# A change to a kernel

A Trainium2 kernel in raw Bass. Each change is traced through the code before it is run; then its result is given, and at the end why.

## The inputs

From the reference program:

~~~python
kernel_name = 'mk_lm_tower_d1_tok_ids1024_r4_0fcf2e'
~~~

The reference program's inputs, by name, type and shape:

~~~text
x: int32 [8, 512]
L0_tok_emb: float32 [8000, 256]
L0_attn_Wk: float32 [256, 1024]
L0_attn_Wv: float32 [256, 1024]
L0_attn_Wo: float32 [1024, 256]
L0_attn_gate: float32 [16, 2]
L0_attn_freqs: float32 [16, 64]
L0_ffn_w1: float32 [1024, 256]
L0_ffn_conv_w: float32 [1024, 1, 3]
L0_ffn_conv_b: float32 [1024]
L0_ffn_w2: float32 [256, 1024]
~~~

## The kernel

This version passes the check below. Parts that the changes do not touch are left out, as marked.

~~~python
from contextlib import ExitStack
import numpy as np
import concourse.bass as bass
from concourse import mybir
F32 = mybir.dt.float32
F16 = mybir.dt.float16
I32 = mybir.dt.int32
U32 = mybir.dt.uint32
ALU = mybir.AluOpType
ACT = mybir.ActivationFunctionType
AX = mybir.AxisListType
P = 128
SEQS, T, D, C = 8, 512, 256, 1024
VOCAB = 8000
TT = T // P
CT = C // P
DT = D // P
ROWS = SEQS * TT
GROUPS = 4
GC = CT // GROUPS
ROUND = 1.5 * 2.0**23
UNIT = 64.0
ROUND_UNIT = ROUND * UNIT
TURN = 2.0 * np.pi
PHASE = 10.0
KEY_SCALE = float(np.float32(PHASE * UNIT / TURN))
SIN_SCALE = float(np.nextafter(np.float32(TURN / UNIT), np.float32(0)))
TURN_HI = np.floor(TURN * 2**12) / 2**12
TURN_LO = float(np.float32(TURN - TURN_HI))
INV_TURN = float(np.float32(1 / TURN))
PI_DOWN = float(np.nextafter(np.float32(np.pi), np.float32(0)))
HALF_PI = float(np.float32(np.pi / 2))
Q16 = 1536.0
LN_EPS = 1e-5
QUANT_EPS = 1e-5
UP = {3: (0, 1, 2), 4: (3, 4, 5), 5: (6, 7, None)}
def up_tiles(j, ffn):
    return UP.get(j, (None,) * 3) if ffn else (None,) * 3
def upto(b, j, per=CT):
    return b * per + (j + 1)
def wait_for(eng, sem, count):
    if isinstance(count, int) and count <= 0:
        return
    eng.wait_ge(sem, count)
def build(nc, tokens, emb, w_key, w_value, w_out, small, w_up, w_down, shape_consts, out):
    with ExitStack() as ctx:
        def sb(name, shape, dt=F32):
            return ctx.enter_context(nc.sbuf_tensor(name, shape, dt))
        def ps(name, shape, dt=F32):
            return ctx.enter_context(nc.psum_tensor(name, shape, dt))
        def sem(name):
            return ctx.enter_context(nc.semaphore(name))
# ... lines 53 to 59 left out
        bias = smalls[:, 6 * CT:7 * CT]
# ... lines 61 to 65 left out
        down_w = sb("down_w", [P, CT, D], F16)
        ident = sb("ident", [P, P])
        ident16 = sb("ident16", [P, P], F16)
# ... lines 69 to 72 left out
        minus_q16 = sb("minus_q16", [1, P], F16)
        down_colsum = sb("down_colsum", [1, D], F16)
# ... lines 75 to 88 left out
        h2 = sb("h2", [P, TT, D])
        x_norm = sb("x_norm", [P, TT, D])
        x_parts = sb("x_parts", [P, 2, DT, T], F16)
        xq_parts = sb("xq_parts", [P, 2, DT, T], F16)
# ... lines 93 to 97 left out
        rot = sb("rot", [P, 4, T])
        att = [sb(f"att{i}", [P, T]) for i in range(2)]
        hid = sb("hid", [P, CT, T])
        hid_q = [sb(f"hid_q{i}", [P, C], F16) for i in range(2)]
        hid_qt = [sb(f"hid_qt{i}", [P, CT, P], F16) for i in range(2)]
# ... lines 103 to 105 left out
        hmax = sb("hmax", [P, TT])
        h_unscale = sb("h_unscale", [P, TT])
        h_scale = sb("h_scale", [P, TT])
        out_scale = sb("out_scale", [P, TT])
# ... lines 110 to 116 left out
        down_stage = mem_flat[1][:, 0:CT * D]
        pos_row = h2[:, 0:2, :].rearrange("p a d -> p (a d)")
        angles = [rotor[:, g * GC:(g + 1) * GC, 0, :] for g in range(GROUPS)]
        turns = [hid[:, g * GC:(g + 1) * GC, :] for g in range(GROUPS)]
        uv_ps = ps("uv_ps", [P, 2 * T])
        u_ps, v_ps = uv_ps[:, 0:T], uv_ps[:, T:2 * T]
        o_ps = ps("o_ps", [P, TT, D])
        turn_ps = ps("turn_ps", [P, 2 * T])
        hp = [ps(f"hp{i}", [P, T]) for i in range(2)]
        qt_ps = hp[0][:, :].bitcast(F16)
        down_ps = hp[1][:, 0:D]
        idx_in, key_in, value_in, out_w_in = sem("idx_in"), sem("key_in"), sem("value_in"), sem("out_w_in")
        up_in, down_in, small_in = sem("up_in"), sem("down_in"), sem("small_in")
        encoded = [sem("encoded_first"), sem("encoded_second"), sem("encoded_others")]
        gathered = [sem("gathered_first"), sem("gathered_second"), sem("gathered_others")]
        consts_set, idents_cleared, idents_set = sem("consts_set"), sem("idents_cleared"), sem("idents_set")
        pos_set, pos_ready, angle_ready, turns_rounded, turns_ready = (
            sem("pos_set"), sem("pos_ready"), sem("angle_ready"), sem("turns_rounded"), sem("turns_ready"))
        angle_step, rotor_abs, rotor_ready = sem("angle_step"), sem("rotor_abs"), sem("rotor_ready")
        key_hi, value_hi, weights_split = sem("key_hi"), sem("value_hi"), sem("weights_split")
# ... lines 137 to 145 left out
        scanned, filled, post_ready, pair_ready, att_ready, out_done = (
            sem("scanned"), sem("filled"), sem("post_ready"), sem("pair_ready"), sem("att_ready"), sem("out_done"))
        h2_ready, stats2_ready, norm2_ready, rstd2_step = (
            sem("h2_ready"), sem("stats2_ready"), sem("norm2_ready"), sem("rstd2_step"))
        x2_ready, quant_step, xq_ready, xqt_ready, xq_hi, xq_rest, xq_lo = (
            sem("x2_ready"), sem("quant_step"), sem("xq_ready"), sem("xqt_ready"), sem("xq_hi"), sem("xq_rest"),
            sem("xq_lo"))
        up_ready, mid_ready, left_ready, conv_ready, hid_ready = (
            sem("up_ready"), sem("mid_ready"), sem("left_ready"), sem("conv_ready"), sem("hid_ready"))
        ht_ready, hscale_step, outscale_ready, hq_ready, qt_ready, qt_copied, down_ready, y_ready = (
            sem("ht_ready"), sem("hscale_step"), sem("outscale_ready"), sem("hq_ready"), sem("qt_ready"),
            sem("qt_copied"), sem("down_ready"), sem("y_ready"))
        stored = sem("stored")
        def h_tile(b, i, n=1):
            return h[:, bass.ds((b * TT + i) * D, n * D)]
        block = ctx.enter_context(nc.Block())
        @block.sync
        def _(sp):
            sp.dma_start(idx[:, :], tokens).then_inc(idx_in, 16)
            sp.dma_start(smalls[:, :], small).then_inc(small_in, 16)
            encoding = shape_consts[:, 0:TT * D]
            sp.dma_start(h_tile(0, 0, TT), encoding).then_inc(encoded[0], 16)
            sp.dma_start(up_stage, w_up).then_inc(up_in, 16)
            sp.wait_ge(gathered[0], 16 * TT)
            sp.dma_start(h_tile(1, 0, TT), encoding).then_inc(encoded[1], 16)
            sp.dma_start(key_stage, w_key).then_inc(key_in, 16)
            sp.dma_start(h[:, 2 * TT * D:].rearrange("p (b x) -> p b x", b=SEQS - 2),
                         encoding.rearrange("p (b x) -> p b x", b=1).broadcast_to([P, SEQS - 2, TT * D])
                         ).then_inc(encoded[2], 16)
            sp.dma_start(down_stage, w_down).then_inc(down_in, 16)
            sp.dma_start(value_stage, w_value).then_inc(value_in, 16)
            sp.dma_start(inv_sqrt[:, :], shape_consts[:, TT * D:]).then_inc(out_w_in, 16)
            sp.dma_start(out_w[:, :, :].rearrange("p c d -> p (c d)"), w_out).then_inc(out_w_in, 16)
            def store(b):
                wait_for(sp, y_ready, upto(b, TT - 1, TT))
                sp.dma_start(out[:, bass.ds(b * TT * D, TT * D)], h_tile(b, 0, TT)).then_inc(stored, 16)
            with sp.Fori(0, SEQS) as b:
                store(b)
            sp.wait_ge(stored, 16 * SEQS)
        @block.gpsimd
        def _(pool):
            pool.memset(ident[:, :], 0.0).then_inc(idents_cleared, 1)
            pool.memset(ident16[:, :], 0.0).then_inc(idents_cleared, 1)
            pool.memset(minus_ident[:, :], 0.0).then_inc(idents_cleared, 1)
            pool.memset(minus_ident16[:, :], 0.0).then_inc(idents_cleared, 1)
            pool.iota(hid[:, CT - 1, :].bitcast(I32), pattern=[[1, T]], base=0, channel_multiplier=0).then_inc(pos_set, 1)
            def gather(b):
                part = min(b, 2)
                if b <= 2:
                    pool.wait_ge(encoded[part], 16)
                for i in range(b * TT, (b + 1) * TT):
                    pool.indirect_dma_start(
                        out=h[:, i * D:(i + 1) * D], out_offset=None, in_=emb,
                        in_offset=bass.IndirectOffsetOnAxis(ap=idx[:, i:i + 1].bitcast(U32), axis=0),
                        bounds_check=VOCAB - 1, oob_is_err=True, compute_op=ALU.add).then_inc(gathered[part], 16)
            def rsqrt(norm, rstd, step, base):
                shifted, result = rstd[:, 0, :], rstd[:, 1, :]
                pool.tensor_tensor(shifted, norm[:, :, 1], c_eps[:, :], ALU.add).then_inc(step, 1)
                wait_for(pool, step, base + 1)
                pool.tensor_tensor(result, shifted, c_minus_half[:, :], ALU.pow).then_inc(step, 1)
            def scales(norm, rstd, offset, step, base):
                rsqrt(norm, rstd, step, base)
                minus_mean, result = offset[:, 0, :], offset[:, 1, :]
                pool.tensor_tensor(minus_mean, norm[:, :, 0], c_minus_one[:, :], ALU.mult).then_inc(step, 1)
                wait_for(pool, step, base + 3)
                pool.tensor_tensor(result, minus_mean, rstd[:, 1, :], ALU.mult).then_inc(step, 1)
            def norm1_scales(b):
                wait_for(pool, norm1_ready, b + 1)
                wait_for(pool, x_ready, b)
                scales(norm1, rstd1, offset1, rstd1_step, b * 4)
            def norm2_scales(p):
                wait_for(pool, norm2_ready, p + 1)
                scales(norm2, rstd2, offset2, rstd2_step, p * 4)
# ... lines 219 to 228 left out
            def fill(b, j):
                wait_for(pool, scanned, upto(b, j))
                m, q = mem[j % 2], prod[j % 2]
                pool.tensor_tensor(m[:, :, 1:T + 1:2], m[:, :, 0:T:2], q[:, :, 0:T:2], ALU.add).then_inc(filled, 1)
            def add_parts(b, j):
                wait_for(pool, post_ready, upto(b, j))
                pool.tensor_tensor(rot[:, 0:2, :], rot[:, 0:2, :], rot[:, 2:4, :], ALU.add).then_inc(pair_ready, 1)
                wait_for(pool, pair_ready, upto(b, j))
                wait_for(pool, out_done, upto(b, j - 2))
                pool.tensor_tensor(att[j % 2][:, :], rot[:, 0, :], rot[:, 1, :], ALU.add).then_inc(att_ready, 1)
            def sequence(b, ffn, more):
                for j in range(CT):
                    if ffn and j == 0:
                        add_parts(b - 1, CT - 1)
                    fill(b, j)
                    if ffn and j == 1:
                        norm2_scales(b - 1)
                    if more and j == 1:
                        norm1_scales(b + 1)
                    if j > 0:
                        add_parts(b, j - 1)
            sequence(0, False, True)
            with pool.Fori(1, SEQS - 1) as b:
                sequence(b, True, True)
            sequence(SEQS - 1, True, False)
            add_parts(SEQS - 1, CT - 1)
            norm2_scales(SEQS - 1)
        @block.scalar
        def _(act):
            act.preload_act_table_set("silu_and_others")
            act.wait_ge(pos_set, 1)
            act.activation(pos_row[:, :], hid[:, CT - 1, :].bitcast(I32), ACT.Copy).then_inc(pos_ready, 1)
            act.wait_ge(small_in, 16)
            act.wait_ge(pos_ready, 1)
            for g in range(GROUPS):
# ... lines 264 to 266 left out
                act.wait_ge(angle_ready, g + 1)
                act.activation(turns[g], angles[g], ACT.Copy, scale=INV_TURN, bias=ROUND).then_inc(turns_rounded, 1)
                act.wait_ge(turns_rounded, g + 1)
                act.activation(turns[g], turns[g], ACT.Copy, bias=-ROUND).then_inc(turns_ready, 1)
            act.wait_ge(key_in, 16)
            act.activation(key_w[:, 0, :, :].rearrange("p k c -> p (k c)"), key_stage, ACT.Copy,
                           scale=KEY_SCALE).then_inc(key_hi, 1)
            def turns_again(g):
                act.wait_ge(angle_step, 2 * (g + 1))
                act.activation(turns[g], angles[g], ACT.Copy, scale=INV_TURN, bias=ROUND).then_inc(turns_rounded, 1)
                act.wait_ge(turns_rounded, GROUPS + g + 1)
                act.activation(turns[g], turns[g], ACT.Copy, bias=-ROUND).then_inc(turns_ready, 1)
            act.wait_ge(zeros_set, 1)
            def rotor_trig(g):
                act.wait_ge(angle_step, 2 * GROUPS + 2 * (g + 1))
                act.activation(turns[g], angles[g], ACT.Abs).then_inc(rotor_abs, 1)
                act.activation(rotor[:, g * GC:(g + 1) * GC, 1, :], angles[g], ACT.Sin).then_inc(rotor_abs, 1)
                act.wait_ge(rotor_abs, 2 * g + 2)
                act.activation(angles[g], turns[g], ACT.Sin, bias=half_pi[:, :], scale=-1.0).then_inc(rotor_ready, 1)
            def normalise(b):
                for i in range(TT):
                    x = act.activation(x_norm[:, i, :], h_tile(b, i), ACT.Identity, scale=rstd1[:, 1, i:i + 1],
                                       bias=offset1[:, 1, i:i + 1])
                x.then_inc(x_ready, 1)
            def split_high(b, k):
                wait_for(act, xt_ready, upto(b, k, DT))
                if k == 0:
                    wait_for(act, v_ready, upto(b, -1))
                act.activation(x_parts[:, 0, k, :], uv_ps[:, k * T:(k + 1) * T], ACT.Copy).then_inc(x_hi, 1)
            def split_low(b, k):
                wait_for(act, x_rest, upto(b, k, DT))
                act.activation(x_parts[:, 1, k, :], uv_ps[:, k * T:(k + 1) * T], ACT.Copy).then_inc(x_lo, 1)
            def normalise2(p):
                wait_for(act, rstd2_step, (p + 1) * 4)
                for i in range(TT):
                    x = act.activation(x_norm[:, i, :], h2[:, i, :], ACT.Identity, scale=rstd2[:, 1, i:i + 1],
                                       bias=offset2[:, 1, i:i + 1])
                x.then_inc(x2_ready, 1)
            def round_x(p):
                wait_for(act, quant_step, p * 4 + 3)
                for i in range(TT):
                    x = act.activation(x_norm[:, i, :], x_norm[:, i, :], ACT.Copy, scale=x_scale[:, i:i + 1], bias=ROUND)
                x.then_inc(quant_step, 1)
            def split_xq_high(p):
                wait_for(act, xqt_ready, p + 1)
                act.activation(xq_parts[:, 0, :, :].rearrange("p k t -> p (k t)"), turn_ps[:, :], ACT.Copy).then_inc(xq_hi, 1)
            def split_xq_low(p):
                wait_for(act, xq_rest, p + 1)
                act.activation(xq_parts[:, 1, :, :].rearrange("p k t -> p (k t)"), turn_ps[:, :], ACT.Copy).then_inc(xq_lo, 1)
            def round_phase(b, j):
                wait_for(act, u_ready, upto(b, j))
                wait_for(act, whole_ready, upto(b, j - 1))
                act.activation(rounded[:, :], u_ps[:, :], ACT.Copy, bias=ROUND_UNIT).then_inc(round_ready, 1)
                wait_for(act, round_ready, upto(b, j))
                wait_for(act, frac_ready, upto(b, j - 1))
                act.activation(whole[:, :], rounded[:, :], ACT.Copy, bias=-ROUND_UNIT).then_inc(whole_ready, 1)
            def trig(b, j):
                k = key[j % 4]
                wait_for(act, post_ready, upto(b, j - 4))
                wait_for(act, frac_ready, upto(b, j))
                act.activation(k[:, 0, 1:T + 1], u_ps[:, :], ACT.Abs).then_inc(abs_ready, 1)
                act.activation(k[:, 1, 1:T + 1], u_ps[:, :], ACT.Sin, scale=SIN_SCALE)
                wait_for(act, abs_ready, upto(b, j))
                act.activation(k[:, 0, 1:T + 1], k[:, 0, 1:T + 1], ACT.Sin, bias=half_pi[:, :],
                               scale=-SIN_SCALE).then_inc(trig_ready, 1)
            def conv_mid(p, i):
                wait_for(act, up_ready, upto(p, i))
                act.activation(hid[:, i, :], hp[i % 2][:, :], ACT.Copy, scale=taps[:, 3 * i + 1:3 * i + 2]).then_inc(mid_ready, 1)
            def silu(p, i):
                wait_for(act, conv_ready, upto(p, i))
                act.activation(hid[:, i, :], hid[:, i, :], ACT.Silu, bias=bias[:, i:i + 1]).then_inc(hid_ready, 1)
            def quantise(p, i):
                wait_for(act, hscale_step, upto(p, i, TT) * 3)
                if i >= 2:
                    wait_for(act, qt_ready, upto(p, i - 2, TT))
                act.activation(hid_q[i % 2][:, :], turn_ps[:, :], ACT.Copy, bias=Q16,
                               scale=h_scale[:, i:i + 1]).then_inc(hq_ready, 1)
            def copy_qt(p, i):
                wait_for(act, qt_ready, upto(p, i, TT))
                if i >= 2:
                    wait_for(act, down_ready, upto(p, i - 2, TT))
                act.activation(hid_qt[i % 2][:, :, :].rearrange("p c t -> p (c t)"), qt_ps, ACT.Copy).then_inc(qt_copied, 1)
            def sequence(b, ffn, more):
                p = b - 1
                for j in range(CT):
                    first, second, third = up_tiles(j, ffn)
                    before_third = up_tiles(j - 1, ffn)[2]
                    next_first = up_tiles(j + 1, ffn)[0]
                    if ffn and j == 6:
                        copy_qt(p, 0)
                        quantise(p, 1)
                    if more and j == 3:
                        wait_for(act, rstd1_step, (b + 2) * 4)
                    if j < CT - 1:
                        round_phase(b, j + 1)
                        if ffn and j == 2:
                            round_x(p)
                        if before_third is not None:
                            silu(p, before_third)
                        if second is not None:
                            conv_mid(p, second)
                        trig(b, j + 1)
                        if ffn and j == 2:
                            split_xq_high(p)
                            split_xq_low(p)
                    elif more:
                        split_high(b + 1, 0)
                        if ffn:
                            copy_qt(p, 2)
                        split_low(b + 1, 0)
                        split_high(b + 1, 1)
                        split_low(b + 1, 1)
                        if ffn:
                            quantise(p, 3)
                        round_phase(b + 1, 0)
                        if ffn:
                            copy_qt(p, 3)
                        trig(b + 1, 0)
                    else:
                        copy_qt(p, 2)
                        quantise(p, 3)
                        copy_qt(p, 3)
                    if first is not None:
                        silu(p, first)
                    if third is not None:
                        conv_mid(p, third)
                    if second is not None:
                        silu(p, second)
                    if not ffn and j in (0, 2, 4):
                        rotor_trig(j // 2 + 1)
                    if more and j == 3:
                        normalise(b + 1)
                    if ffn and j == 1:
                        normalise2(p)
                    if next_first is not None:
                        conv_mid(p, next_first)
                    if ffn and j == 5:
                        quantise(p, 0)
                    if ffn and j == 6:
                        copy_qt(p, 1)
                        quantise(p, 2)
# ... lines 408 to 423 left out
            act.wait_ge(colsum_ready, 1)
            act.activation(down_colsum[:, :], hp[1][0:1, 0:D], ACT.Copy).then_inc(colsum_set, 1)
            sequence(0, False, True)
            with act.Fori(1, SEQS - 1) as b:
                sequence(b, True, True)
            sequence(SEQS - 1, True, False)
            last = SEQS - 1
            normalise2(last)
            round_x(last)
            split_xq_high(last)
            split_xq_low(last)
            for i in range(CT):
                conv_mid(last, i)
                if i:
                    silu(last, i - 1)
            silu(last, CT - 1)
            quantise(last, 0)
            for i in range(TT):
                copy_qt(last, i)
                if i < TT - 1:
                    quantise(last, i + 1)
        @block.tensor
        def _(pe):
            pe.wait_ge(zeros_set, 1)
            pe.wait_ge(abs_summed, 2)
            pe.matmul(hp[0][:, 0:2], ones[:, :], abs_sum[:, :], start=True, stop=True).then_inc(abs_total, 1)
            pe.wait_ge(idents_set, 4)
            def turn_half(dest, k):
                for i in range(TT):
                    tr = pe.matmul(dest[:, k * T + i * P:k * T + (i + 1) * P], x_norm[:, i, k * P:(k + 1) * P],
                                   ident[:, :], is_transpose=True, start=i == 0, stop=False, skip_group_check=True)
                return tr
            def take_off(dest, parts, k):
                return pe.matmul(dest[:, k * T:(k + 1) * T], minus_ident16[:, :], parts[:, 0, k, :], start=False,
                                 stop=True, skip_group_check=True)
            def turn_tokens(b, k):
                if k == 0:
                    wait_for(pe, x_ready, b + 1)
                    wait_for(pe, trig_ready, upto(b, -1))
                else:
                    wait_for(pe, prod_ready, upto(b, -1))
                turn_half(uv_ps, k).then_inc(xt_ready, 1)
            def take_off_high(b, k):
                wait_for(pe, x_hi, upto(b, k, DT))
                take_off(uv_ps, x_parts, k).then_inc(x_rest, 1)
            def project(ps_tile, weights, j, signal, more=False):
                n = 0
                for w, x in ((0, 0), (1, 0), (0, 1)):
                    for k in range(DT):
                        mm = pe.matmul(ps_tile[:, :], weights[:, w, k, j * P:(j + 1) * P], x_parts[:, x, k, :],
                                       start=n == 0, stop=n == 3 * DT - 1 and not more,
                                       skip_group_check=more)
                        n += 1
                mm.then_inc(signal, 1)
            def project_key(b, j):
                if j == 0:
                    wait_for(pe, x_lo, upto(b, -1, DT) + DT)
                wait_for(pe, trig_ready, upto(b, j - 1))
                project(u_ps, key_w, j, u_ready, more=True)
            def project_value(b, j):
                wait_for(pe, prod_ready, upto(b, j - 1))
                project(v_ps, value_w, j, v_ready)
            def drop_turns(b, j):
                wait_for(pe, whole_ready, upto(b, j))
                pe.matmul(u_ps[:, :], minus_ident[:, :], whole[:, :], start=False, stop=True,
                          skip_group_check=True).then_inc(frac_ready, 1)
            def project_out(b, j):
                wait_for(pe, att_ready, upto(b, j))
                if j == 0:
                    wait_for(pe, h2_ready, b)
                for i in range(TT):
                    mm = pe.matmul(o_ps[:, i, :], att[j % 2][:, i * P:(i + 1) * P], out_w[:, j, :],
                                   start=j == 0 and i % 2 == 0, stop=j == CT - 1, skip_group_check=True)
                mm.then_inc(out_done, 1)
            def turn_xq(p):
                wait_for(pe, xq_ready, p + 1)
                turn_half(turn_ps, 0)
                turn_half(turn_ps, 1).then_inc(xqt_ready, 1)
            def take_off_xq(p):
                wait_for(pe, xq_hi, p + 1)
                take_off(turn_ps, xq_parts, 0)
                take_off(turn_ps, xq_parts, 1).then_inc(xq_rest, 1)
            def up(p, i):
                if i == 0:
                    wait_for(pe, xq_lo, p + 1)
                if i >= 2:
                    wait_for(pe, conv_ready, upto(p, i - 2))
                for x in range(2):
                    for k in range(DT):
                        mm = pe.matmul(hp[i % 2][:, :], up_w[:, k, i * P:(i + 1) * P], xq_parts[:, x, k, :],
                                       start=x == 0 and k == 0, stop=x == 1 and k == DT - 1)
                mm.then_inc(up_ready, 1)
            def turn_hid(p, i):
                if i == 0:
                    wait_for(pe, hid_ready, upto(p, CT - 1))
                else:
                    wait_for(pe, hq_ready, upto(p, i - 1, TT))
                for c in range(CT):
                    tr = pe.transpose(turn_ps[:, c * P:(c + 1) * P], hid[:, c, i * P:(i + 1) * P], ident[:, :])
                tr.then_inc(ht_ready, 1)
            def turn_q(p, i):
                wait_for(pe, hq_ready, upto(p, i, TT))
                if i:
                    wait_for(pe, qt_copied, upto(p, i - 1, TT))
                for c in range(CT):
                    tr = pe.transpose(qt_ps[:, c * P:(c + 1) * P], hid_q[i % 2][:, c * P:(c + 1) * P], ident16[:, :])
                tr.then_inc(qt_ready, 1)
            def down(p, i):
                wait_for(pe, qt_copied, upto(p, i, TT))
                if i == 0:
                    wait_for(pe, conv_ready, upto(p, CT - 1))
                else:
                    wait_for(pe, y_ready, upto(p, i - 1, TT))
                for c in range(CT):
                    pe.matmul(down_ps, hid_qt[i % 2][:, c, :], down_w[:, c, :], start=c == 0, stop=False)
                pe.matmul(down_ps, minus_q16[:, :], down_colsum[:, :], start=False, stop=True).then_inc(down_ready, 1)
            def sequence(b, ffn, more):
                p = b - 1
                for j in range(CT):
                    _, second, third = up_tiles(j, ffn)
                    next_first = up_tiles(j + 1, ffn)[0]
                    if ffn and j == 6:
                        turn_hid(p, 1)
                        turn_q(p, 0)
                    if j < CT - 1:
                        project_key(b, j + 1)
                        if second is not None:
                            up(p, second)
                        if ffn and j == 1:
                            project_out(p, CT - 1)
                        project_value(b, j + 1)
                        if ffn and j == 6:
                            down(p, 0)
                        drop_turns(b, j + 1)
                        if ffn and j == 2:
                            turn_xq(p)
                            take_off_xq(p)
                    else:
                        if ffn:
                            turn_hid(p, 3)
                        if more:
                            turn_tokens(b + 1, 0)
                        if ffn:
                            turn_q(p, 2)
                        if more:
                            take_off_high(b + 1, 0)
                            turn_tokens(b + 1, 1)
                            take_off_high(b + 1, 1)
                        if ffn:
                            down(p, 2)
                        if more:
                            project_key(b + 1, 0)
                        if ffn:
                            turn_q(p, 3)
                        if more:
                            project_value(b + 1, 0)
                            drop_turns(b + 1, 0)
                        if ffn:
                            down(p, 3)
                    if third is not None:
                        up(p, third)
                    if ffn and j == 6:
                        turn_hid(p, 2)
                        turn_q(p, 1)
                    if ffn and j == 5:
                        turn_hid(p, 0)
                    if j >= 2:
                        project_out(b, j - 2)
                    elif ffn and j == 0:
                        project_out(p, CT - 2)
                    if next_first is not None:
                        up(p, next_first)
                    if ffn and j == 6:
                        down(p, 1)
# ... lines 598 to 606 left out
            for c in range(CT):
                mm = pe.matmul(hp[1][0:1, 0:D], ones16[:, :], down_w[:, c, :], start=c == 0, stop=c == CT - 1)
            mm.then_inc(colsum_ready, 1)
            pe.wait_ge(out_w_in, 32)
            sequence(0, False, True)
            pe.wait_ge(colsum_set, 1)
            with pe.Fori(1, SEQS - 1) as b:
                sequence(b, True, True)
            sequence(SEQS - 1, True, False)
            last = SEQS - 1
            project_out(last, CT - 2)
            project_out(last, CT - 1)
            turn_xq(last)
            take_off_xq(last)
            for i in range(CT):
                up(last, i)
            turn_hid(last, 0)
            for i in range(TT):
                turn_q(last, i)
                if i < TT - 1:
                    turn_hid(last, i + 1)
                down(last, i)
        @block.vector
        def _(dve):
            dve.memset(c_eps[:, :], LN_EPS)
            dve.memset(c_minus_one[:, :], -1.0)
            dve.memset(c_minus_half[:, :], -0.5).then_inc(consts_set, 1)
            dve.memset(ones[:, :], 1.0)
            dve.memset(ones16[:, :], 1.0)
            dve.memset(minus_q16[:, :], -Q16)
# ... lines 637 to 652 left out
            def subtract_turns(g, n, parts):
                dve.wait_ge(turns_ready, n + 1)
                for k, part in enumerate(parts):
                    if k:
                        dve.wait_ge(angle_step, 2 * n + k)
                    dve.scalar_tensor_tensor(angles[g], turns[g], -part, angles[g], ALU.mult, ALU.add).then_inc(angle_step, 1)
            def subtract_again(g):
                subtract_turns(g, GROUPS + g, (TURN,))
                dve.wait_ge(angle_step, 2 * (GROUPS + g) + 1)
                dve.tensor_scalar(angles[g], angles[g], PI_DOWN, -PI_DOWN, ALU.min, ALU.max).then_inc(angle_step, 1)
            def split_weights(w, stage, scale, high):
                dve.wait_ge(high, 1)
                dve.scalar_tensor_tensor(w[:, 1, :, :].rearrange("p k c -> p (k c)"), stage, scale,
                                         w[:, 0, :, :].rearrange("p k c -> p (k c)"), ALU.mult,
                                         ALU.subtract).then_inc(weights_split, 1)
            subtract_turns(0, 0, (TURN_HI, TURN_LO))
            dve.wait_ge(up_in, 16)
            dve.tensor_reduce(abs_sum[:, 0:1], up_stage, AX.X, ALU.add, apply_absolute_value=True).then_inc(abs_summed, 1)
            subtract_turns(1, 1, (TURN_HI, TURN_LO))
            statistics(0)
# ... lines 673 to 684 left out
            for n, stage in enumerate((up_stage, down_stage)):
                dve.tensor_scalar(stage, stage, w_scale[:, n:n + 1], 1.0, ALU.mult, ALU.min).then_inc(w_step, 1)
            for n, stage in enumerate((up_stage, down_stage)):
                dve.wait_ge(w_step, 3 + n)
                dve.tensor_scalar(stage, stage, -1.0, ROUND, ALU.max, ALU.add).then_inc(w_step, 1)
            subtract_again(1)
            for n, (stage, w) in enumerate(((up_stage, up_w[:, :, :].rearrange("p k c -> p (k c)")),
                                            (down_stage, down_w[:, :, :].rearrange("p c d -> p (c d)")))):
                dve.wait_ge(w_step, 5 + n)
                dve.tensor_scalar(w, stage, ROUND, None, ALU.subtract).then_inc(ternary, 1)
            split_weights(value_w, value_stage, UNIT, value_hi)
            dve.wait_ge(ternary, 2)
# ... lines 697 to 700 left out
            def products(b, j):
                q, k = prod[j % 2], key[j % 4]
                if isinstance(b, int) and b == 0 and j % GC == 0:
                    dve.wait_ge(rotor_ready, j // GC + 1)
                v = v_ps[:, :].rearrange("p (a t) -> p a t", a=1).broadcast_to([P, 2, T])
                wait_for(dve, v_ready, upto(b, j))
                wait_for(dve, filled, upto(b, j - 2))
                dve.tensor_tensor(q[:, 0:2, :], v, rotor[:, j, :, :], ALU.mult)
                wait_for(dve, trig_ready, upto(b, j))
                dve.tensor_tensor(q[:, 2:4, :], v, k[:, :, 0:T], ALU.mult).then_inc(prod_ready, 1)
            def scans(b, j):
                q, m = prod[j % 2], mem[j % 2]
                wait_for(dve, prod_ready, upto(b, j))
                wait_for(dve, post_ready, upto(b, j - 2))
                for s in range(4):
                    r = dve.tensor_tensor_scan(m[:, s, 2:T + 2:2], q[:, s, 0:T:2], q[:, s, 1:T:2], 0.0, ALU.add, ALU.add)
                r.then_inc(scanned, 1)
            def rotate_back(b, j):
                m, k = mem[j % 2], key[j % 4]
                wait_for(dve, filled, upto(b, j))
                wait_for(dve, att_ready, upto(b, j - 1))
                dve.scalar_tensor_tensor(rot[:, 0:2, :], m[:, 0:2, 1:T + 1], gate[:, j, 0:1], rotor[:, j, :, :],
                                         ALU.mult, ALU.mult)
                dve.scalar_tensor_tensor(rot[:, 2:4, :], m[:, 2:4, 1:T + 1], gate[:, j, 1:2], k[:, :, 1:T + 1],
                                         ALU.mult, ALU.mult).then_inc(post_ready, 1)
            def residual(p):
                wait_for(dve, out_done, upto(p, CT - 1))
                for i in range(TT):
                    r = dve.scalar_tensor_tensor(h2[:, i, :], o_ps[:, i, :], inv_sqrt[:, i:i + 1], h_tile(p, i),
                                                 ALU.mult, ALU.add)
                r.then_inc(h2_ready, 1)
                wait_for(dve, h2_ready, p + 1)
                for i in range(TT):
                    r = dve.bn_stats(stats2[:, i, :], h2[:, i, :])
                r.then_inc(stats2_ready, 1)
                wait_for(dve, stats2_ready, p + 1)
                dve.memset(aggregate_go[:, :], 0.0)
                for i in range(TT):
                    r = dve.bn_aggr(norm2[:, i, :], stats2[:, i, :])
                r.then_inc(norm2_ready, 1)
            def scale_x(p):
                wait_for(dve, x2_ready, p + 1)
                dve.tensor_reduce(amax[:, :], x_norm[:, :, :], AX.X, ALU.max, apply_absolute_value=True).then_inc(quant_step, 1)
                wait_for(dve, quant_step, p * 4 + 1)
                dve.tensor_scalar(x_unscale[:, :], amax[:, :], QUANT_EPS, 1.0 / 127.0, ALU.max, ALU.mult).then_inc(quant_step, 1)
                wait_for(dve, quant_step, p * 4 + 2)
                dve.reciprocal(x_scale[:, :], x_unscale[:, :]).then_inc(quant_step, 1)
            def unscale_x(p):
                wait_for(dve, quant_step, p * 4 + 4)
                for i in range(TT):
                    r = dve.tensor_scalar(x_norm[:, i, :], x_norm[:, i, :], ROUND, x_unscale[:, i:i + 1], ALU.subtract, ALU.mult)
                r.then_inc(xq_ready, 1)
            def side_taps(p, i):
                wait_for(dve, mid_ready, upto(p, i))
                dve.scalar_tensor_tensor(hid[:, i, 1:T], hp[i % 2][:, 0:T - 1], taps[:, 3 * i:3 * i + 1], hid[:, i, 1:T],
                                         ALU.mult, ALU.add).then_inc(left_ready, 1)
                wait_for(dve, left_ready, upto(p, i))
                dve.scalar_tensor_tensor(hid[:, i, 0:T - 1], hp[i % 2][:, 1:T], taps[:, 3 * i + 2:3 * i + 3],
                                         hid[:, i, 0:T - 1], ALU.mult, ALU.add).then_inc(conv_ready, 1)
            def hid_scale(p, i):
                n = (p * TT + i) * 3
                wait_for(dve, ht_ready, upto(p, i, TT))
                dve.tensor_reduce(hmax[:, i:i + 1], turn_ps[:, :], AX.X, ALU.max, apply_absolute_value=True).then_inc(hscale_step, 1)
                wait_for(dve, hscale_step, n + 1)
                dve.tensor_scalar(h_unscale[:, i:i + 1], hmax[:, i:i + 1], QUANT_EPS, 1.0 / 127.0, ALU.max,
                                  ALU.mult).then_inc(hscale_step, 1)
                wait_for(dve, hscale_step, n + 2)
                dve.reciprocal(h_scale[:, i:i + 1], h_unscale[:, i:i + 1]).then_inc(hscale_step, 1)
                dve.tensor_scalar(out_scale[:, i:i + 1], h_unscale[:, i:i + 1], w_mean[:, 1:2], None,
                                  ALU.mult).then_inc(outscale_ready, 1)
            def finish(p, i):
                wait_for(dve, outscale_ready, upto(p, i, TT))
                wait_for(dve, down_ready, upto(p, i, TT))
                dve.scalar_tensor_tensor(h_tile(p, i), down_ps, out_scale[:, i:i + 1], h2[:, i, :], ALU.mult,
                                         ALU.add).then_inc(y_ready, 1)
            def sequence(b, ffn, more):
                p = b - 1
                for j in range(CT):
                    first, second, third = up_tiles(j, ffn)
                    if j > 0 or not ffn:
                        products(b, j)
                    if ffn and j == 2:
                        scale_x(p)
                    if ffn and j == 0:
                        rotate_back(p, CT - 1)
                    if first is not None and j > 3:
                        side_taps(p, first)
                    if ffn and j == 6:
                        hid_scale(p, 1)
                    if ffn and j == 7:
                        finish(p, 1)
                        hid_scale(p, 3)
                    scans(b, j)
                    if ffn and j == 2:
                        unscale_x(p)
                    if first is not None and j == 3:
                        side_taps(p, first)
                    if second is not None:
                        side_taps(p, second)
                    if ffn and j == 1:
                        residual(p)
                    if more and j == 0:
                        statistics(b + 1)
                    if j > 0:
                        rotate_back(b, j - 1)
                    if ffn and j == 6:
                        finish(p, 0)
                    if third is not None:
                        side_taps(p, third)
                    if ffn and j == 5:
                        hid_scale(p, 0)
                    if ffn and j == 6:
                        hid_scale(p, 2)
                    if ffn and j == 7:
                        finish(p, 2)
                    if j == 7 and more:
                        products(b + 1, 0)
                    if ffn and j == 7:
                        finish(p, 3)
            sequence(0, False, True)
            dve.wait_ge(gathered[2], 16 * TT * (SEQS - 2))
            with dve.Fori(1, SEQS - 1) as b:
                sequence(b, True, True)
            sequence(SEQS - 1, True, False)
            last = SEQS - 1
            rotate_back(last, CT - 1)
            residual(last)
            scale_x(last)
            unscale_x(last)
            for i in range(CT):
                side_taps(last, i)
            hid_scale(last, 0)
            for i in range(TT):
                if i < TT - 1:
                    hid_scale(last, i + 1)
                finish(last, i)
def shape_constants():
    pos = np.arange(T, dtype=np.float32)[:, None]
    i = np.arange(D)
    denom = np.power(np.float32(10000.0), (2 * (i // 2)).astype(np.float32) / np.float32(D)).astype(np.float32)
    angle = (pos / denom).astype(np.float32)
    enc = np.where(i % 2 == 0, np.sin(angle), np.cos(angle)).astype(np.float32)
    enc = enc.reshape(TT, P, D).transpose(1, 0, 2).reshape(P, TT * D)
    inv = (1.0 / (UNIT * np.sqrt(np.arange(1, T + 1, dtype=np.float64)))).astype(np.float32).reshape(TT, P).T
    return np.ascontiguousarray(np.concatenate([enc, inv], axis=1))
def kernel(x, L0_tok_emb, L0_attn_Wk, L0_attn_Wv, L0_attn_Wo, L0_attn_gate, L0_attn_freqs, L0_ffn_w1,
# ... lines 847 to 849 left out
    def rows_to_partitions(a, tiles):
        a = np.asarray(a)
        return a.reshape(tiles, P, -1).transpose(1, 0, 2).reshape(P, -1)
# ... lines 853 to 857 left out
        rows_to_partitions(np.asarray(L0_ffn_conv_b).reshape(C, 1), CT)], axis=1)
# ... lines 859 to 871 left out
    args = [nc.dram_tensor(k, v.shape, mybir.dt.from_np(v.dtype), kind="ExternalInput").ap() for k, v in arrays.items()]
    result = nc.dram_tensor("result", (P, ROWS * D), F32, kind="ExternalOutput").ap()
# ... lines 874 to 878 left out
~~~

## The check

Each version is built for the chip and then run in the instruction-level simulator with its race detector on. The run must end, and the outputs must be finite and agree with the reference within bounds. A version can fail by a data race, a semaphore race, a deadlock, NaN or inf, wrong values, a read of memory that it has not written, or a refusal by the build. The simulator fills memory that was never written with NaN and refuses most reads of bytes that still belong to an earlier tile. The race detector takes semaphore waits and drains, with what follows from them, as order. Queue order serves between TensorE's matmuls and transposes, except in the row-tile case below; on another engine it does not order a compute instruction's write after an earlier compute instruction's read, whatever the distance. It also counts as data races, when nothing orders them, two engines on one PSUM bank and 32-partition quadrant, reads included; two matmuls from different row tiles of one tiling mode into one bank and quadrant; and two Pool instructions in which different Q7 cores both read or both write the same 16 partitions, the cores being counted from each operand's start partition. A wait on an engine's compute instruction covers its earlier compute instructions. Most reads of SBUF or PSUM bytes last written under another tensor's name are refused, padding included.

## Change 1, to the kernel above

~~~diff
--- before.py
+++ after.py
@@ -123,8 +123,11 @@
         o_ps = ps("o_ps", [P, TT, D])
         turn_ps = ps("turn_ps", [P, 2 * T])
         hp = [ps(f"hp{i}", [P, T]) for i in range(2)]
-        qt_ps = hp[0][:, :].bitcast(F16)
-        down_ps = hp[1][:, 0:D]
+        turned_hid = [turn_ps[:, :], uv_ps[:, :]]
+        qt_ps = [hp[0][:, :].bitcast(F16), o_ps[:, 0:2, :].rearrange("p a d -> p (a d)").bitcast(F16)]
+        down_ps = [hp[1][:, 0:D], o_ps[:, 2, :]]
+        def buffer(p, i, buffers):
+            return buffers[i % 2 if isinstance(p, int) and p == SEQS - 1 else 0]
         idx_in, key_in, value_in, out_w_in = sem("idx_in"), sem("key_in"), sem("value_in"), sem("out_w_in")
         up_in, down_in, small_in = sem("up_in"), sem("down_in"), sem("small_in")
         encoded = [sem("encoded_first"), sem("encoded_second"), sem("encoded_others")]
@@ -155,6 +158,7 @@
         ht_ready, hscale_step, outscale_ready, hq_ready, qt_ready, qt_copied, down_ready, y_ready = (
             sem("ht_ready"), sem("hscale_step"), sem("outscale_ready"), sem("hq_ready"), sem("qt_ready"),
             sem("qt_copied"), sem("down_ready"), sem("y_ready"))
+        out_bank, last_pair, last_turned = sem("out_bank"), sem("last_pair"), sem("last_turned")
         stored = sem("stored")
         def h_tile(b, i, n=1):
             return h[:, bass.ds((b * TT + i) * D, n * D)]
@@ -251,7 +255,6 @@
             with pool.Fori(1, SEQS - 1) as b:
                 sequence(b, True, True)
             sequence(SEQS - 1, True, False)
-            add_parts(SEQS - 1, CT - 1)
             norm2_scales(SEQS - 1)
         @block.scalar
         def _(act):
@@ -339,13 +342,14 @@
                 wait_for(act, hscale_step, upto(p, i, TT) * 3)
                 if i >= 2:
                     wait_for(act, qt_ready, upto(p, i - 2, TT))
-                act.activation(hid_q[i % 2][:, :], turn_ps[:, :], ACT.Copy, bias=Q16,
+                act.activation(hid_q[i % 2][:, :], buffer(p, i, turned_hid), ACT.Copy, bias=Q16,
                                scale=h_scale[:, i:i + 1]).then_inc(hq_ready, 1)
             def copy_qt(p, i):
                 wait_for(act, qt_ready, upto(p, i, TT))
                 if i >= 2:
                     wait_for(act, down_ready, upto(p, i - 2, TT))
-                act.activation(hid_qt[i % 2][:, :, :].rearrange("p c t -> p (c t)"), qt_ps, ACT.Copy).then_inc(qt_copied, 1)
+                act.activation(hid_qt[i % 2][:, :, :].rearrange("p c t -> p (c t)"), buffer(p, i, qt_ps),
+                               ACT.Copy).then_inc(qt_copied, 1)
             def sequence(b, ffn, more):
                 p = b - 1
                 for j in range(CT):
@@ -365,6 +369,8 @@
                             silu(p, before_third)
                         if second is not None:
                             conv_mid(p, second)
+                        if first is not None:
+                            silu(p, first)
                         trig(b, j + 1)
                         if ffn and j == 2:
                             split_xq_high(p)
@@ -386,8 +392,6 @@
                         copy_qt(p, 2)
                         quantise(p, 3)
                         copy_qt(p, 3)
-                    if first is not None:
-                        silu(p, first)
                     if third is not None:
                         conv_mid(p, third)
                     if second is not None:
@@ -430,18 +434,19 @@
             last = SEQS - 1
             normalise2(last)
             round_x(last)
-            split_xq_high(last)
-            split_xq_low(last)
+            for k in range(DT):
+                act.wait_ge(last_turned, k + 1)
+                act.activation(xq_parts[:, 0, k, :], turn_ps[:, k * T:(k + 1) * T], ACT.Copy).then_inc(xq_hi, 1)
             for i in range(CT):
                 conv_mid(last, i)
                 if i:
                     silu(last, i - 1)
             silu(last, CT - 1)
             quantise(last, 0)
-            for i in range(TT):
-                copy_qt(last, i)
-                if i < TT - 1:
-                    quantise(last, i + 1)
+            for i in range(1, TT):
+                quantise(last, i)
+                copy_qt(last, i - 1)
+            copy_qt(last, TT - 1)
         @block.tensor
         def _(pe):
             pe.wait_ge(zeros_set, 1)
@@ -494,7 +499,10 @@
                 for i in range(TT):
                     mm = pe.matmul(o_ps[:, i, :], att[j % 2][:, i * P:(i + 1) * P], out_w[:, j, :],
                                    start=j == 0 and i % 2 == 0, stop=j == CT - 1, skip_group_check=True)
-                mm.then_inc(out_done, 1)
+                    if isinstance(b, int) and b == SEQS - 1 and j == CT - 1 and i % 2 == 1:
+                        mm.then_inc(out_bank, 1)
+                if not (isinstance(b, int) and b == SEQS - 1 and j == CT - 1):
+                    mm.then_inc(out_done, 1)
             def turn_xq(p):
                 wait_for(pe, xq_ready, p + 1)
                 turn_half(turn_ps, 0)
@@ -505,7 +513,7 @@
                 take_off(turn_ps, xq_parts, 1).then_inc(xq_rest, 1)
             def up(p, i):
                 if i == 0:
-                    wait_for(pe, xq_lo, p + 1)
+                    wait_for(pe, xq_lo, p + (DT if isinstance(p, int) and p == SEQS - 1 else 1))
                 if i >= 2:
                     wait_for(pe, conv_ready, upto(p, i - 2))
                 for x in range(2):
@@ -514,29 +522,37 @@
                                        start=x == 0 and k == 0, stop=x == 1 and k == DT - 1)
                 mm.then_inc(up_ready, 1)
             def turn_hid(p, i):
+                two = isinstance(p, int) and p == SEQS - 1
                 if i == 0:
                     wait_for(pe, hid_ready, upto(p, CT - 1))
-                else:
+                elif not two:
                     wait_for(pe, hq_ready, upto(p, i - 1, TT))
+                elif i >= 2:
+                    wait_for(pe, hq_ready, upto(p, i - 2, TT))
                 for c in range(CT):
-                    tr = pe.transpose(turn_ps[:, c * P:(c + 1) * P], hid[:, c, i * P:(i + 1) * P], ident[:, :])
+                    tr = pe.transpose(buffer(p, i, turned_hid)[:, c * P:(c + 1) * P], hid[:, c, i * P:(i + 1) * P],
+                                      ident[:, :])
                 tr.then_inc(ht_ready, 1)
             def turn_q(p, i):
+                two = isinstance(p, int) and p == SEQS - 1
                 wait_for(pe, hq_ready, upto(p, i, TT))
-                if i:
-                    wait_for(pe, qt_copied, upto(p, i - 1, TT))
+                if i >= (2 if two else 1):
+                    wait_for(pe, qt_copied, upto(p, i - (2 if two else 1), TT))
                 for c in range(CT):
-                    tr = pe.transpose(qt_ps[:, c * P:(c + 1) * P], hid_q[i % 2][:, c * P:(c + 1) * P], ident16[:, :])
+                    tr = pe.transpose(buffer(p, i, qt_ps)[:, c * P:(c + 1) * P], hid_q[i % 2][:, c * P:(c + 1) * P],
+                                      ident16[:, :])
                 tr.then_inc(qt_ready, 1)
             def down(p, i):
+                two = isinstance(p, int) and p == SEQS - 1
                 wait_for(pe, qt_copied, upto(p, i, TT))
                 if i == 0:
                     wait_for(pe, conv_ready, upto(p, CT - 1))
-                else:
-                    wait_for(pe, y_ready, upto(p, i - 1, TT))
+                elif not two or i >= 2:
+                    wait_for(pe, y_ready, upto(p, i - (2 if two else 1), TT))
                 for c in range(CT):
-                    pe.matmul(down_ps, hid_qt[i % 2][:, c, :], down_w[:, c, :], start=c == 0, stop=False)
-                pe.matmul(down_ps, minus_q16[:, :], down_colsum[:, :], start=False, stop=True).then_inc(down_ready, 1)
+                    pe.matmul(buffer(p, i, down_ps), hid_qt[i % 2][:, c, :], down_w[:, c, :], start=c == 0, stop=False)
+                pe.matmul(buffer(p, i, down_ps), minus_q16[:, :], down_colsum[:, :], start=False,
+                          stop=True).then_inc(down_ready, 1)
             def sequence(b, ffn, more):
                 p = b - 1
                 for j in range(CT):
@@ -616,15 +632,17 @@
             last = SEQS - 1
             project_out(last, CT - 2)
             project_out(last, CT - 1)
-            turn_xq(last)
-            take_off_xq(last)
+            wait_for(pe, xq_ready, last + 1)
+            for k in range(DT):
+                turn_half(turn_ps, k).then_inc(last_turned, 1)
             for i in range(CT):
                 up(last, i)
             turn_hid(last, 0)
+            turn_hid(last, 1)
             for i in range(TT):
                 turn_q(last, i)
-                if i < TT - 1:
-                    turn_hid(last, i + 1)
+                if i < TT - 2:
+                    turn_hid(last, i + 2)
                 down(last, i)
         @block.vector
         def _(dve):
@@ -724,8 +742,12 @@
                 dve.scalar_tensor_tensor(rot[:, 2:4, :], m[:, 2:4, 1:T + 1], gate[:, j, 1:2], k[:, :, 1:T + 1],
                                          ALU.mult, ALU.mult).then_inc(post_ready, 1)
             def residual(p):
-                wait_for(dve, out_done, upto(p, CT - 1))
-                for i in range(TT):
+                final = isinstance(p, int) and p == SEQS - 1
+                if not final:
+                    wait_for(dve, out_done, upto(p, CT - 1))
+                for i in range(TT):
+                    if final and i % 2 == 0:
+                        dve.wait_ge(out_bank, i // 2 + 1)
                     r = dve.scalar_tensor_tensor(h2[:, i, :], o_ps[:, i, :], inv_sqrt[:, i:i + 1], h_tile(p, i),
                                                  ALU.mult, ALU.add)
                 r.then_inc(h2_ready, 1)
@@ -760,7 +782,8 @@
             def hid_scale(p, i):
                 n = (p * TT + i) * 3
                 wait_for(dve, ht_ready, upto(p, i, TT))
-                dve.tensor_reduce(hmax[:, i:i + 1], turn_ps[:, :], AX.X, ALU.max, apply_absolute_value=True).then_inc(hscale_step, 1)
+                dve.tensor_reduce(hmax[:, i:i + 1], buffer(p, i, turned_hid), AX.X, ALU.max,
+                                  apply_absolute_value=True).then_inc(hscale_step, 1)
                 wait_for(dve, hscale_step, n + 1)
                 dve.tensor_scalar(h_unscale[:, i:i + 1], hmax[:, i:i + 1], QUANT_EPS, 1.0 / 127.0, ALU.max,
                                   ALU.mult).then_inc(hscale_step, 1)
@@ -771,7 +794,7 @@
             def finish(p, i):
                 wait_for(dve, outscale_ready, upto(p, i, TT))
                 wait_for(dve, down_ready, upto(p, i, TT))
-                dve.scalar_tensor_tensor(h_tile(p, i), down_ps, out_scale[:, i:i + 1], h2[:, i, :], ALU.mult,
+                dve.scalar_tensor_tensor(h_tile(p, i), buffer(p, i, down_ps), out_scale[:, i:i + 1], h2[:, i, :], ALU.mult,
                                          ALU.add).then_inc(y_ready, 1)
             def sequence(b, ffn, more):
                 p = b - 1
@@ -824,15 +847,25 @@
             sequence(SEQS - 1, True, False)
             last = SEQS - 1
             rotate_back(last, CT - 1)
+            dve.wait_ge(post_ready, upto(last, CT - 1))
+            dve.tensor_tensor(rot[:, 0:2, :], rot[:, 0:2, :], rot[:, 2:4, :], ALU.add).then_inc(last_pair, 1)
+            dve.wait_ge(last_pair, 1)
+            dve.wait_ge(out_done, upto(last, CT - 3))
+            dve.tensor_tensor(att[(CT - 1) % 2][:, :], rot[:, 0, :], rot[:, 1, :], ALU.add).then_inc(att_ready, 1)
             residual(last)
             scale_x(last)
             unscale_x(last)
+            for k in range(DT):
+                dve.wait_ge(xq_hi, last + 1 + k)
+                dve.tensor_tensor(xq_parts[:, 1, k, :], turn_ps[:, k * T:(k + 1) * T], xq_parts[:, 0, k, :],
+                                  ALU.subtract).then_inc(xq_lo, 1)
             for i in range(CT):
                 side_taps(last, i)
             hid_scale(last, 0)
+            hid_scale(last, 1)
             for i in range(TT):
-                if i < TT - 1:
-                    hid_scale(last, i + 1)
+                if i < TT - 2:
+                    hid_scale(last, i + 2)
                 finish(last, i)
 def shape_constants():
     pos = np.arange(T, dtype=np.float32)[:, None]
~~~

### Trace

1. Hunks in order.
 - PSUM views: `turned_hid` (turn_ps, uv_ps), `qt_ps` (hp[0], o_ps columns 0-511 as F16) and `down_ps` (hp[1], o_ps[:, 2, :]), chosen by `buffer`.
 - Semaphores `out_bank`, `last_pair`, `last_turned`.
 - Pool: the final `add_parts(SEQS - 1, CT - 1)` goes.
 - ScalarE: `quantise` and `copy_qt` take a buffer; `silu(p, first)` moves ahead of `trig`; the tail splits per bank of turn_ps and issues quantise one ahead.
 - TensorE: `project_out` signals out_bank for (7,7); `up` waits xq_lo 9; turn_hid, turn_q and down use distance 2 for p = 7; the tail drops take_off_xq.
 - VectorE: residual waits per bank; hid_scale and finish take a buffer; the tail does the last add_parts and the low half of xq.

2. Which trips switch buffers? `isinstance(p, int) and p == SEQS - 1` holds only for p = 7. Inside `Fori`, p is a loop expression; in sequence(0) it is -1 and in sequence(7) it is 6. Only calls with `last` alternate, so earlier trips keep buffer 0.

3. PSUM layout. uv_ps, o_ps and turn_ps are 4 KiB each, two banks each; hp is two more, eight in all, unchanged. `o_ps[:, 0:2, :]` is 512 fp32, exactly bank 0 of o_ps, and 1024 F16 after the bitcast, matching CT*P. `o_ps[:, 2, :]` starts at 512 fp32, in bank 1. The F16 transpose writes unit-step even runs on 4-byte boundaries, which the Trainium skill's PSUM page gives as the form that lands each element in place. The tensor names stay the same, so no stale-name read arises.

4. Silu move. `first` is 0, 3, 6 at j = 3, 4, 5, all below CT-1, so no silu is lost and the order 0..7 stays. Does waiting conv_ready before trig(b, j+1) close a cycle?
 - j = 3: silu 0 needs side_taps(0), which on VectorE follows products(b,3) and scans(b,3). They need trig(b,3), issued at ACT j = 2.
 - j = 4: conv_mid(4) needs up(4), which waits conv_ready(2) from VectorE j = 3; silu 3 needs products(b,4), hence trig(b,4), issued at ACT j = 3.
 - j = 5: conv_mid(7) needs up(7), which waits conv_ready(5) from VectorE j = 4; silu 6 needs side_taps(6) after products(b,5) with trig(b,5), issued at j = 4.
 
 None needs trig(b, j+1), and round_phase(b, j+1), which feeds drop_turns, is still earlier. hid_ready 8 of a trip comes from silu(7), still after trig at j = 5.

5. Last add_parts on VectorE. Pool raises att_ready to 63. `rotate_back(last, 7)` waits `att_ready` 63, so Pool has finished reading rot before it is rewritten. Then `dve.wait_ge(post_ready, upto(last, CT - 1))` = 64 orders both products before the in-place add, and `last_pair` 1 orders the second add. att[1] was last read by project_out(7,5); `out_done` upto(last, 5) = 62 covers that.
 Can two engines' increments confuse a wait on att_ready? VectorE posts the 64th only after seeing all 63 from Pool, so a wait for 63 is met by Pool's and for 64 by VectorE's. pair_ready's missing 64th increment has no waiter.

6. Residual. out_done stops at 63. Its highest remaining waits are Pool's 61 (add_parts(7,6) waits upto(7,4)) and VectorE's 62. TensorE then writes o_ps bank 1 while VectorE reads bank 0, which are different banks.
 Does h2 lose its ordering against finish(6,3)'s read? The post_ready 64 wait covers all earlier VectorE instructions, finish(6,3) included. ACT's normalise2(6) reads were ordered by x2_ready in scale_x(6).

7. xq tail. TensorE waits xq_ready 8, which follows residual and hid_scale(6,3); ACT's quantise(6,3) read of turn_ps was covered by turn_q(6,3)'s hq_ready wait. Half 0 posts last_turned 1, half 1 posts 2, each filling one bank. ACT copies bank k after last_turned k+1, making xq_hi 8 and 9; VectorE waits 8+k, so it reads bank k after ACT, while ACT may be on the other bank.
 The subtract has one PSUM input and one SBUF input with an F16 SBUF output, legal for VectorE. It computes F16(x - hi), what the identity matmul route gave. xq_lo goes 7 to 8 and 9; `up(last, 0)` waits 7 + 2 = 9, which carries xq_hi 9 transitively. ACT's seven increments precede VectorE's by the chain through TensorE. xq_parts' earlier readers, up(6, ·), precede last_turned in TensorE order.

8. Does leaving the turn_half group with stop=False matter? `last_mm` has no observable effect according to the Trainium skill's PSUM page. The matmuls carry skip_group_check=True, and the passing split already reads turn_ps before its stop. Whether the builder objects to the later `pe.transpose` is not shown by any printed line; it remains a small residual doubt.

9. Double buffer by hand, p = 7.
 - TensorE: th0, th1, tq0, th2, d0, tq1, th3, d1, tq2, d2, tq3, d3.
 - ACT: q0, q1, c0, q2, c1, q3, c2, c3.
 - VectorE: s0, s1, s2, f0, s3, f1, f2, f3.
 
 th0 waits hid_ready 64. th1 has no wait: uv_ps's last readers before it are trig on ACT (covered by hid_ready) and products on VectorE (covered by xq_ready). s0, q0, then tq0; th2 waits hq 0. s1, q1, c0 lets d0 go; f0 follows s2, which needs only th2. tq1 needs hq 1; th3 waits hq 1; q2 needs s2 and qt 0; c1 needs qt 1; d1 then needs qt_copied 1. s3 after f0, q3 needs qt 1. tq2 waits hq 2 and qt_copied 0; c2 waits down 0; d2 waits y_ready 0. tq3 waits qt_copied 1; c3 waits down 1; d3 waits y_ready 1. The order completes.

10. Bank conflicts in that tail. tq1 and tq3 use o_ps bank 0, read by c1 and c3; tq3 is held by qt_copied 1. d1 and d3 use o_ps bank 1, read by f1 and f3; d3 is held by y_ready 1. On turn_ps and uv_ps, VectorE's reduce precedes ACT's quantise by hscale_step, and th2 and th3 follow the matching hq. Residual's o_ps reads precede tq1 through xq_ready 8.

11. Counts: hscale_step is still three per tile in order, n = (28+i)*3; y_ready reaches 32 in order, so `store(7)` ends. hid_q is guarded by qt_ready(i-2) and hid_qt by down_ready(i-2).

12. Forecast: the version should pass. The riskiest new access is turn_hid(last, 1) overwriting uv_ps without a wait of its own; the hid_ready 64 wait of turn_hid(last, 0), with xq_ready 8 before it, closes it. The open group on turn_ps is the remaining doubt.

Verdict before the run: it passes the check (chance of passing: 85 in 100).

### Result

The version passed the check.

## Why change 1 passed

A near version failed with a data race:

~~~text
PsumBankConflict: PSUM bank conflict (core 0): DVE READ(o_ps) and the earlier PE WRITE(o_ps) both use PSUM bank 2, partitions 0-31, and nothing orders them: the earlier instruction is PE instruction #2169 and engine DVE is only synchronized with PE instructions through #2168.
Prior Instruction I-2149 :  PE Matmult out=[dt.float32@o_ps_set+256:[[1024, 128], [1, 256]]] in=[dt.float32@out_w_set+1792:[[2048, 128], [1, 256]], dt.float32@att1_set+128:[[512, 128], [1, 128]]] start_tensor_calc=False stop_tensor_calc=True tile_size=(128, 128) tile_position=(0, 0)  update:S[out_tile]++1
[cut]
~~~

From that version to this one:

~~~diff
--- before.py
+++ after.py
@@ -159,5 +159,5 @@
             sem("ht_ready"), sem("hscale_step"), sem("outscale_ready"), sem("hq_ready"), sem("qt_ready"),
             sem("qt_copied"), sem("down_ready"), sem("y_ready"))
-        out_tile, last_pair, last_turned = sem("out_tile"), sem("last_pair"), sem("last_turned")
+        out_bank, last_pair, last_turned = sem("out_bank"), sem("last_pair"), sem("last_turned")
         stored = sem("stored")
         def h_tile(b, i, n=1):
@@ -500,6 +500,6 @@
                     mm = pe.matmul(o_ps[:, i, :], att[j % 2][:, i * P:(i + 1) * P], out_w[:, j, :],
                                    start=j == 0 and i % 2 == 0, stop=j == CT - 1, skip_group_check=True)
-                    if isinstance(b, int) and b == SEQS - 1 and j == CT - 1:
-                        mm.then_inc(out_tile, 1)
+                    if isinstance(b, int) and b == SEQS - 1 and j == CT - 1 and i % 2 == 1:
+                        mm.then_inc(out_bank, 1)
                 if not (isinstance(b, int) and b == SEQS - 1 and j == CT - 1):
                     mm.then_inc(out_done, 1)
@@ -747,6 +747,6 @@
                     wait_for(dve, out_done, upto(p, CT - 1))
                 for i in range(TT):
-                    if final:
-                        dve.wait_ge(out_tile, i + 1)
+                    if final and i % 2 == 0:
+                        dve.wait_ge(out_bank, i // 2 + 1)
                     r = dve.scalar_tensor_tensor(h2[:, i, :], o_ps[:, i, :], inv_sqrt[:, i:i + 1], h_tile(p, i),
                                                  ALU.mult, ALU.add)
~~~

The easiest break was the last residual, which now starts before all of `project_out(last, CT - 1)` is done. `o_ps` is [128, 4, 256] fp32, so tiles 0 and 1 share one 2 KiB PSUM bank and tiles 2 and 3 the next. `if isinstance(b, int) and b == SEQS - 1 and j == CT - 1 and i % 2 == 1:` posts `out_bank` only after a bank's second tile, and `dve.wait_ge(out_bank, i // 2 + 1)` holds VectorE until then. VectorE may then read bank 0 while TensorE writes bank 1.

The near version posted `out_tile` after each tile and waited `i + 1`. The message shows DVE reading `o_ps` with a PE write to PSUM bank 2 unordered: VectorE is synchronized through #2168, the write is #2169. The printed write starts at `o_ps_set+256`, tile 1, so the read is likely that of tile 0. The bytes are disjoint, the bank is not. The rule is in the message, in the check's text and in the Trainium skill's PSUM page: two engines on one bank and quadrant collide, even at disjoint columns.

The reused banks hold too: `turn_q` waits `qt_copied` and `down` waits `y_ready` two tiles back.

The trace in hindsight. The forecast was right. Step 6 decided it: out_bank after i = 1 and i = 3, waits of 1 and 2 before i = 0 and i = 2, so the two engines stay in different banks; the near version's message confirms that this is the exposed place. Recounted: the wait 7 + 2 = 9 on xq_lo, out_done ending at 63, VectorE's wait of 62, and 32 y_ready all agree. Step 8 left open whether the builder objects to turn_ps groups left at `stop=False`; the pass settles that for the builder and simulator, while a chip run is not run. Step 9's order, issued by hand, is borne out by the run ending.

To carry over. When a wait for a whole PSUM result is split into finer signals, check that each signal comes after the last write to that bank, not just to the tile being read.
